# A change to a kernel

A Trainium2 kernel in raw Bass. Each change is traced through the code before it is run; then its result is given, and at the end why.

## The inputs

From the reference program:

~~~python
kernel_name = 'mk_conv_seq_d1_conv_nhwc128_r2_d59a15'
~~~

The reference program's inputs, by name, type and shape:

~~~text
x: float32 [32, 32, 32, 64]
L0_conv_ln1_g: float32 [64]
L0_conv_ln1_b: float32 [64]
L0_conv_qkv_w: float32 [64, 192]
L0_conv_qkv_b: float32 [192]
L0_conv_proj_w: float32 [64, 64]
L0_conv_proj_b: float32 [64]
L0_conv_rpb: float32 [225, 4]
L0_conv_ln2_g: float32 [64]
L0_conv_ln2_b: float32 [64]
L0_conv_fc1_w: float32 [64, 256]
L0_conv_fc1_b: float32 [256]
L0_conv_fc2_w: float32 [256, 64]
L0_conv_fc2_b: float32 [64]
~~~

## The kernel

This version passes the check below. Parts that the changes do not touch are left out, as marked.

~~~python
from contextlib import ExitStack
import numpy as np
import concourse.bass as bass
from concourse import mybir
F32, F32R, I32 = mybir.dt.float32, mybir.dt.float32r, mybir.dt.int32
ACT = mybir.ActivationFunctionType
ALU = mybir.AluOpType
AXX = mybir.AxisListType.X
P = 128
BATCH, SIDE, C = 32, 32, 64
WIN, SHIFT, HEADS = 8, 4, 4
HD = C // HEADS
N = WIN * WIN
FF = 4 * C
GI = P // SIDE
GROUPS = BATCH // GI
ROW = SIDE * C
PIECE = WIN * C
PIECES = ROW // PIECE
QUADS = (SIDE // WIN) * GI
BANK = 512
IMG = 4 * P
EPS = 1e-5
NEG = -1e9
UPPER = -(1 << 12)
def rel_pos_index():
    at = np.stack(np.meshgrid(np.arange(WIN), np.arange(WIN), indexing="ij")).reshape(2, -1)
# ... lines 28 to 55 left out
def count_of(g, s, lag):
    return (QUADS // 2) * g + (s - lag) // 2 + 1
def bank_tasks(first, last):
    k = QUADS // GI
    tasks = [(0, "K", 1), (1, "Q", 1), (3, "V", 1), (k, "K", 2), (k + 1, "Q", 2), (k + 3, "V", 2),
             (2 * k, "K", 3), (2 * k, "Q", 3), (2 * k + 3, "V", 3)]
# ... lines 62 to 68 stand in the diff
    return sorted(tasks, key=lambda task: task[0])
FIRST_TASKS = [("XT", 0), ("XT", 1), ("XT", 2), ("XT", 3), ("K", 0), ("Q", 0), ("V", 0)]
GROUP_TASKS = len(bank_tasks(False, False))
BEFORE_GROUP_1 = len(FIRST_TASKS) + len(bank_tasks(True, False))
ALL_TASKS = BEFORE_GROUP_1 + (GROUPS - 2) * GROUP_TASKS + len(bank_tasks(False, True))
assert GROUP_TASKS % 2 == 0
def place(task, groups=0):
    return task % 2, GROUP_TASKS // 2 * groups + task // 2
# ... lines 77 to 80 left out
def places(g, first, last):
    if first:
        found = {task: place(t) for t, task in enumerate(FIRST_TASKS)}
    else:
        found = {(kind, i % GI): place(BEFORE_GROUP_1 - GROUP_TASKS + t, g - 1)
                 for t, (_, kind, i) in enumerate(bank_tasks(False, False)) if i == GI}
    return found | {(kind, i): (b, n) for _, kind, i, b, n in tasks_of(g, first, last)}
# ... lines 88 to 90 left out
        for par in (1, 0):
            group(2 * k + 2 - par, par, False, False)
    group(GROUPS - 1, 1, False, True)
PARAM_COLUMNS = [("wqkv", 3 * P), ("gain", 2), ("shift", 2), ("bqkv", 3), ("bf1", 2), ("bproj", C),
                 ("bf2", 1), ("rpb", HEADS * N), ("mask", 2 * P), ("wproj", P), ("w1", 2 * P),
                 ("w2", 2 * C), ("proj", C)]
def build(nc, x_d, params_d, out_d):
    with ExitStack() as ctx:
        def sb(name, *shape, dtype=F32):
            return ctx.enter_context(nc.sbuf_tensor(name, [P, *shape], dtype))
        def sem(name):
            return ctx.enter_context(nc.semaphore(name))
        bank = [ctx.enter_context(nc.psum_tensor(f"bank{i}", [P, BANK], F32)) for i in range(8)]
        x = sb("x", GROUPS * ROW)
        xn = sb("xn", ROW)
        xT = sb("xT", GI * IMG)
        qT = [sb(f"qT{i}", IMG) for i in range(2)]
        kT = [sb(f"kT{i}", IMG) for i in range(2)]
        kX = [sb(f"kX{i}", 2 * HEADS, IMG) for i in range(2)]
# ... lines 110 to 114 left out
        recip = [sb(f"recip{i}", P) for i in range(4)]
        negmax = [sb(f"negmax{i}", 8) for i in range(4)]
        rowsum = [sb(f"rowsum{i}", 8) for i in range(4)]
        squares = [sb(f"squares{i}", PIECE) for i in range(2)]
        stat_sum = sb("stat_sum", SIDE)
        stat_mean = sb("stat_mean", SIDE)
# ... lines 121 to 126 stand in the diff
        inverse = [sb(f"inverse{i}", 2 * HEADS) for i in range(4)]
        ident = sb("ident", P)
        v_bias = sb("v_bias", P)
        y_bias = sb("y_bias", C)
        bias = [sb(f"bias{i}", BANK) for i in range(2)]
        params = sb("params", sum(width for _, width in PARAM_COLUMNS))
        def param(name):
            at = 0
# ... lines 135 to 139 left out
        w1raw = param("w1")
        w2 = param("w2").rearrange("q (t o) -> q t o", t=2)
        wproj, rpb, mask = param("wproj"), param("rpb"), param("mask")
        gain, shift, bqkv_raw, bf1_raw = (param(k) for k in ("gain", "shift", "bqkv", "bf1"))
        bproj, bf2, proj = param("bproj"), param("bf2"), param("proj")
        wqkv = sb("wqkv", 3, P)
        w1, w1_upper = sb("w1", FF), sb("w1_upper", FF)
        w1_hi, w1_lo = sb("w1_hi", FF, dtype=F32R), sb("w1_lo", FF, dtype=F32R)
        bqkv = sb("bqkv", 2)
        bf1 = sb("bf1", 2)
        xT2 = [sb(f"xT2_{i}", 2, BANK, dtype=F32R) for i in range(2)]
# ... lines 151 to 154 left out
        scores = bank[0:2]
        trans = bank[2:4]
        outs = bank[4:6]
        work = bank[6:8]
        xT2_bank, fc1_bank, fc2_bank, y2_bank = bank[0:2], bank[2:6], bank[6], bank[7]
        x_loaded, params_in = sem("x_loaded"), sem("params_in")
# ... lines 161 to 167 stand in the diff
        shifted = sem("shifted")
        probs_ready = sem("probs_ready")
        sum_ready, inverse_ready = sem("sum_ready"), sem("inverse_ready")
        recip_ready = sem("recip_ready")
        trans_ready = [sem(f"trans_ready{i}") for i in range(2)]
        trans_copied = [sem(f"trans_copied{i}") for i in range(2)]
        outs_ready = [sem(f"outs_ready{i}") for i in range(2)]
        rT_copied = [sem(f"rT_copied{i}") for i in range(2)]
        outs_taken = [sem(f"outs_taken{i}") for i in range(2)]
        work_ready = [sem(f"work_ready{i}") for i in range(2)]
        work_taken = [sem(f"work_taken{i}") for i in range(2)]
        kX_loaded = [sem(f"kX_loaded{i}") for i in range(2)]
        ln_sum, ln_mean, ln_centred = sem("ln_sum"), sem("ln_mean"), sem("ln_centred")
        ln_squares, ln_sq, ln_var = sem("ln_squares"), sem("ln_sq"), sem("ln_var")
        ln_eps, ln_rstd, xn_ready = sem("ln_eps"), sem("ln_rstd"), sem("xn_ready")
        hi_ready, parts_ready = sem("hi_ready"), sem("parts_ready")
        xT2_ready = [sem(f"xT2_ready{i}") for i in range(2)]
        xT2_copied = [sem(f"xT2_copied{i}") for i in range(2)]
# ... lines 186 to 193 stand in the diff
            for a in range(GI):
                for r0, r1, s0 in ((0, SIDE - SHIFT, SHIFT), (SIDE - SHIFT, SIDE, 0)):
                    hbm = group_dma[bass.ds(g * GI + a, 1), s0:s0 + r1 - r0]
                    yield (x[SIDE * a + r0:SIDE * a + r1, bass.ds(g * ROW, ROW)],
                           hbm.rearrange("o r c f -> (o r) (c f)"))
        @block.sync
        def _(sp):
            def load(g):
                for dst, src in rows_of(x_d, g):
                    sp.dma_start(dst, src).then_inc(x_loaded, 16)
            def spread_keys(par):
                for j in range(2 * HEADS):
                    rows = slice(HD * j, HD * (j + 1))
                    sp.dma_start(kX[par][rows, j, :], kT[par][rows, :]).then_inc(kX_loaded[par], 16)
            sp.dma_start(params[:, :], params_d).then_inc(params_in, 16)
# ... lines 209 to 218 stand in the diff
                        sp.wait_ge(work_taken[b], before + 1)
                        spread_keys(i % 2)
                        if i == 1 and load_ahead:
                            sp.wait_ge(x_loaded, 16 * COPIES * (g + 2))
                            load(g + 2)
            group(0, True, False, True)
# ... lines 225 to 228 left out
            with sp.Fori(0, GROUPS) as g:
                sp.wait_ge(out_ready, PIECES * g + PIECES)
                for src, dst in rows_of(out_d, g):
                    sp.dma_start(dst, src).then_inc(stored, 16)
            sp.wait_ge(stored, 16 * COPIES * GROUPS)
        @block.gpsimd
        def _(pool):
# ... lines 236 to 240 left out
            nc.gpsimd.affine_select(out=ident[:, :], in_=ident[:, :], compare_op=ALU.not_equal,
                                    fill=1.0, base=0, pattern=[[-1, P]], channel_multiplier=1)\
              .then_inc(pool_ready, 1)
            nc.gpsimd.memset(kX[1][:, :, :], 0.0).then_inc(zeroed, 1)
            def mean(n, u, cols):
                pool.wait_ge(ln_sum, u)
                nc.gpsimd.tensor_tensor(stat_mean[:, cols], stat_sum[:, cols], one_over_c[:, cols],
                                        ALU.mult).then_inc(ln_mean, 1)
                pool.wait_ge(ln_mean, n + 1)
            def rstd(n, u, cols):
                pool.wait_ge(ln_sq, u)
                nc.gpsimd.tensor_tensor(stat_var[:, cols], stat_sq[:, cols], eps[:, cols], ALU.add)\
                  .then_inc(ln_var, 1)
                pool.wait_ge(ln_var, n + 1)
                nc.gpsimd.tensor_tensor(stat_rstd[:, cols], stat_var[:, cols], minus_half[:, cols],
                                        ALU.pow).then_inc(ln_rstd, 1)
                pool.wait_ge(ln_rstd, n + 1)
            def centre(dst, src, c0, n):
                m = stat_mean[:, c0:c0 + n].unsqueeze(2).to_broadcast([P, n, C])
                return nc.gpsimd.tensor_tensor(dst, src.rearrange("q (a f) -> q a f", f=C), m, ALU.add)
            def scale(j):
# ... lines 262 to 276 stand in the diff
                if not isinstance(s, int) or s >= 4:
                    pool.wait_ge(parts_ready, s - 3)
                centre(xn[:, r * PIECE:(r + 1) * PIECE].rearrange("q (a f) -> q a f", f=C),
                       x[:, bass.ds(s * PIECE, PIECE)], r * WIN, WIN).then_inc(ln_centred, 1)
            def chunk_cols(j):
# ... lines 282 to 289 stand in the diff
                piece = x[:, bass.ds(g * ROW + i * PIECE, PIECE)].rearrange("q (a f) -> q a f", f=C)
                nc.gpsimd.tensor_tensor(piece, piece, y_bias[:, :].unsqueeze(1)
                                        .to_broadcast([P, WIN, C]), ALU.add)
            def group(g, par, first, last):
                for s in range(QUADS):
                    if s >= QUADS - PIECES:
                        if first and s == QUADS - PIECES:
                            pool.wait_ge(y_bias_made, 1)
                        add_y_bias(g, s - (QUADS - PIECES))
                    pool.wait_ge(negmax_ready, QUADS * g + s + 1)
                    top = negmax[s % 4][:, :].unsqueeze(2).to_broadcast([P, 8, N])
                    e = probs[s % 4][:, :].rearrange("q (a m) -> q a m", m=N)
                    nc.gpsimd.tensor_tensor(e, e, top, ALU.add).then_inc(shifted, 1)
# ... lines 303 to 329 stand in the diff
                    centre2(4 * k + d + 4, d)
            for s in range(S - 4, S - 2):
                scale2(s + 2, (s + 2) % 4)
        @block.vector
        def _(dve):
            def row_sum(src, cols, n, u):
                if not isinstance(n, int) or n:
                    dve.wait_ge(ln_mean, n)
                nc.vector.tensor_reduce(stat_sum[:, cols], src.rearrange("q (a f) -> q a f", f=C), AXX,
                                        ALU.add, negate=True).then_inc(ln_sum, 1)
            def square_sum(j, r, u):
                dve.wait_ge(ln_squares, u + 1)
# ... lines 342 to 348 stand in the diff
                dve.sem_inc(scores_taken[b], 1)
                dve.sem_inc(outs_taken[b], 1)
# ... lines 351 to 379 stand in the diff
            for j in range(PIECES):
                dve.wait_ge(ln_rstd, j + 1)
# ... lines 382 to 387 stand in the diff
                        GROUPS + (s - 3 if not isinstance(s, int) or s > 3 else 0), S + s)
            def split(s, r, par):
                dve.wait_ge(xn_ready, S + s + 1)
                if not isinstance(s, int) or s >= 2:
                    dve.wait_ge(xT2_ready[1], s - 1)
                chunk = xn[:, r * PIECE:(r + 1) * PIECE].rearrange("q (a f) -> q a f", f=C)
                hi, lo = parts[par][:, :, 0, :], parts[par][:, :, 1, :]
                nc.vector.tensor_scalar(hi.bitcast(I32), chunk.bitcast(I32), UPPER, None,
                                        ALU.bitwise_and).then_inc(hi_ready, 1)
                dve.wait_ge(hi_ready, s + 1)
                nc.vector.tensor_tensor(lo, chunk, hi, ALU.subtract).then_inc(parts_ready, 1)
            def copy_xT2(s, par):
                dve.wait_ge(xT2_ready[0], s + 1)
                nc.vector.tensor_copy(xT2[par][:, 0, :], xT2_bank[0][:, :]).then_inc(xT2_copied[0], 1)
            def group(g, par, first, last):
                tasks = tasks_of(g, first, last)
                for s in group_slots(last):
# ... lines 405 to 410 stand in the diff
                        b, fill = s % 2, (QUADS // 2) * g + s // 2
                        e = probs[s % 4]
                        dve.wait_ge(scores_ready[b], fill + 1)
                        nc.vector.tensor_tensor(e[:, :], scores[b][:, :],
                                                bias[s % 4 == 3][:, :], ALU.add)\
                          .then_inc(scores_taken[b], 1)
                        dve.wait_ge(scores_taken[b], fill + 2)
# ... lines 418 to 420 left out
                    if at := at_lag(g, s, 1, first, last):
                        q, n = at
                        dve.wait_ge(probs_ready, n)
                        nc.vector.tensor_reduce(rowsum[q % 4][:, :],
                                                probs[q % 4][:, :].rearrange("q (a m) -> q a m", m=N),
                                                AXX, ALU.add).then_inc(sum_ready, 1)
                    if at := at_lag(g, s, PV_LAG, first, last):
# ... lines 428 to 431 left out
                        dst = oT[own][:, :].rearrange("q (w c i y r) -> q i y w r c", w=2, c=WIN,
# ... lines 433 to 435 left out
                        nc.vector.tensor_tensor(dst, o, r, ALU.mult)\
                          .then_inc(outs_taken[b], 1)
                    if at := at_lag(g, s, 1, first, last):
                        q, n = at
                        dve.wait_ge(sum_ready, n)
                        nc.vector.reciprocal(inverse[q % 4][:, :], rowsum[q % 4][:, :])\
# ... lines 442 to 457 stand in the diff
                        dve.wait_ge(work_ready[b], fill + 1)
                        G = g if j >= 4 else g - 1
                        j %= 4
                        w, c0 = j // 2, (j % 2) * SHIFT
                        src = work[b][:, :].rearrange("q (c p f) -> q c p f", c=4, p=2)
                        if (w, c0) != (1, SHIFT):
                            col = WIN * w + c0 + SHIFT
                            dst = x[:, bass.ds(G * ROW, ROW)]\
                                .rearrange("q (p c f) -> q c p f", p=2, f=C)[:, col:col + SHIFT]
                            nc.vector.tensor_tensor(dst, src, dst, ALU.add)\
                              .then_inc(work_taken[b], 1)
                            continue
                        for p, col in ((0, 2 * WIN), (1, 0)):
                            dst = x[:, bass.ds(G * ROW + col * C, SHIFT * C)]\
                                .rearrange("q (c f) -> q c f", f=C)
                            done = nc.vector.tensor_tensor(dst, src[:, :, p, :], dst, ALU.add)
                        done.then_inc(work_taken[b], 1)
# ... lines 475 to 500 stand in the diff
                act.wait_ge(ln_centred, centred_u)
                if not isinstance(u, int) or u >= 2:
                    act.wait_ge(ln_sq, u - 1)
                nc.scalar.activation(squares[j % 2][:, :], xn[:, r * PIECE:(r + 1) * PIECE], ACT.Square,
                                     scale=float(C) ** -0.5).then_inc(ln_squares, 1)
            def take(kind, i, b, fill):
                act.wait_ge(work_ready[b], fill + 1)
                src, par = work[b], i % 2
                if kind == "XT":
                    p, c0 = i // 2, i % 2 * 4
                    dst = xT[:, :].rearrange("q (i p r c) -> q p c i r", p=2, r=WIN, c=WIN)
                    done = nc.scalar.activation(
                        dst[:, p, c0:c0 + 4],
                        src[:, :].rearrange("q (c i r) -> q c i r", c=4, r=WIN), ACT.Copy)
                elif kind == "Q":
                    done = nc.scalar.activation(qT[par][:, :], src[:, :], ACT.Identity,
                                                bias=bqkv[:, 0:1], scale=float(HD) ** -0.5)
                elif kind == "K":
                    done = nc.scalar.activation(kT[par][:, :], src[:, :], ACT.Identity,
                                                bias=bqkv[:, 1:2])
                elif kind == "V":
                    for p in range(2):
                        half = slice(N * p, N * (p + 1))
                        done = nc.scalar.activation(
# ... lines 525 to 532 stand in the diff
              .then_inc(params_ready, 1)
            nc.scalar.activation(bqkv[:, 0:1], bank[0][:, 0:1], ACT.Copy, scale=scale)\
# ... lines 535 to 543 stand in the diff
                act.wait_ge(xT2_ready[1], s + 1)
                nc.scalar.activation(xT2[par][:, 1, :], xT2_bank[1][:, :], ACT.Copy)\
                  .then_inc(xT2_copied[1], 1)
            def group(g, par, first, last):
                tasks = tasks_of(g, first, last)
                for s in group_slots(last):
# ... lines 550 to 559 left out
                    if at := at_lag(g, s, TR_LAG, first, last):
# ... lines 561 to 563 left out
                        nc.scalar.activation(probsT[b][:, :], trans[b][:, :], ACT.Copy)\
                          .then_inc(trans_copied[b], 1)
# ... lines 566 to 569 left out
                          .then_inc(recip_ready, 1)
                    if at := at_lag(g, s, PV_LAG, first, last):
                        b = at[0] % 2
                        act.wait_ge(outs_ready[b], count_of(g, s, PV_LAG))
                        nc.scalar.activation(rT[b][:, :], outs[b][:, P:2 * P], ACT.Copy)\
# ... lines 575 to 582 stand in the diff
            over_groups(act, group)
            def step(s, d, hid, copy, ahead, out):
                par = d % 2
                if hid:
                    for j in range(4):
                        act.wait_ge(fc1_ready, 4 * s + j + 1)
                        nc.scalar.activation(hidden[par][:, j, :], fc1_bank[j][:, :],
                                             ACT.Gelu_apprx_tanh, bias=bf1[:, j % 2:j % 2 + 1])\
                          .then_inc(gelu_done, 1)
                if copy:
                    copy_xT2(s + 1, 1 - par)
                if ahead:
                    square2(s + 3, (d + 3) % 4)
                if out:
# ... lines 597 to 604 stand in the diff
            for s in range(S - 4, S + 1):
                step(s, s % 4, s < S, s + 1 < S, s + 3 < S, True)
        @block.tensor
        def _(pe):
            def mm(out, lhsT, rhs, start=True, stop=True):
                return nc.tensor.matmul(out, lhsT, rhs, start=start, stop=stop)
            def fill(kind, i, b, before, group_par=0):
                if not isinstance(before, int) or before:
                    pe.wait_ge(work_taken[b], before)
                out = work[b]
                if kind == "XT":
                    for k in range(4):
                        jj = 4 * i + k
                        done = nc.tensor.transpose(out[:, k * P:(k + 1) * P],
                                                   xn[:, jj * P:(jj + 1) * P], ident[:, :])
                elif kind in ("Q", "K"):
                    done = mm(out[:, :], wqkv[:, "QKV".index(kind), :],
                              xT[:, i % GI * IMG:(i % GI + 1) * IMG])
                elif kind == "V":
                    for k in range(4):
                        at = i % GI * IMG + k * P
                        done = mm(out[:, k * P:(k + 1) * P], xT[:, at:at + P], wqkv[:, 2, :])
                elif kind == "Y":
                    for k in range(4):
                        jj = 4 * (i % 4) + k
                        done = mm(out[:, k * P:(k + 1) * P], oT[group_par][:, jj * P:(jj + 1) * P],
                                  wproj[:, :])
                done.then_inc(work_ready[b], 1)
            pe.wait_ge(params_in, 16)
            pe.wait_ge(pool_ready, 2)
            for t in range(3):
                mm(bank[0][:, t:t + 1], wraw[:, t, :], shift[:, 0:1], stop=False)
                mm(bank[0][:, t:t + 1], ident[:, :], bqkv_raw[:, t:t + 1], start=False)
# ... lines 638 to 652 stand in the diff
                pe.wait_ge(parts_ready, s + 1)
                for w in range(2):
                    if not isinstance(s, int) or s:
                        pe.wait_ge(xT2_copied[w], s)
                    for k in range(4):
                        done = nc.tensor.transpose(
                            xT2_bank[w][:, k * P:(k + 1) * P],
# ... lines 660 to 665 stand in the diff
                def copied(kind, i):
                    b, before = at_place[kind, i]
                    pe.wait_ge(work_taken[b], before + 1)
                for s in group_slots(last):
                    if last and s == QUADS + 1:
# ... lines 671 to 676 stand in the diff
                        if wi == 0:
                            pe.wait_ge(kX_loaded[two], 16 * KX_DMAS * (2 * g + image // 2 + 1))
                            copied("Q", image)
                        pe.wait_ge(scores_taken[b], before + 1)
                        for p in range(2):
                            at = wi * P + p * N
                            for w in range(2):
                                out = scores[b][w * N:(w + 1) * N, :]\
                                    .rearrange("q (h p m) -> q p h m", h=HEADS, p=2)[:, p]
                                done = mm(out, qT[two][:, at:at + N],
                                          kX[two][:, HEADS * w:HEADS * (w + 1), at:at + N])
                        done.then_inc(scores_ready[b], 1)
                    for ts, kind, i, b, before in tasks:
# ... lines 690 to 694 left out
                        if kind == "XT":
                            pe.wait_ge(xn_ready, PIECES * (g + 1) + i + 1)
# ... lines 697 to 705 left out
                    if at := at_lag(g, s, PV_LAG, first, last):
# ... lines 707 to 711 left out
                        pe.wait_ge(trans_copied[b], count)
                        pe.wait_ge(outs_taken[b], count)
# ... lines 714 to 721 left out
                    for ts, kind, i, b, before in tasks:
                        if ts != s or kind != "Y":
                            continue
                        if i % 4 == 0:
                            for o in range(2):
                                pe.wait_ge(outs_taken[o], (QUADS // 2) * (g + i // 4) + 1)
# ... lines 728 to 749 stand in the diff
                    pe.wait_ge(gelu_done, 4 * s)
                    if not isinstance(s, int) or s >= 2:
                        pe.wait_ge(y2T_copied, s - 1)
                    for half in range(2):
                        for w in range(2):
                            done = mm(fc2_bank[C * w:C * (w + 1), :], w2[:, half, :],
                                      hidden[1 - par][:, 2 * w + half, :], start=half == 0,
                                      stop=half == 1)
                    done.then_inc(fc2_ready, 1)
                if y:
                    pe.wait_ge(y2T_copied, s - 1)
                    if not isinstance(s, int) or s >= 3:
                        pe.wait_ge(out_ready, s - 2)
                    for k in range(4):
                        done = nc.tensor.transpose(y2_bank[:, k * P:(k + 1) * P],
# ... lines 765 to 771 stand in the diff
            for s in range(S - 4, S + 2):
                step(s, s % 2, s < S, s + 1 < S, s <= S, True)
def pack_params(ln1_g, ln1_b, qkv_w, qkv_b, proj_w, proj_b, rpb, ln2_g, ln2_b, fc1_w, fc1_b, fc2_w,
                fc2_b):
    def twice(a):
        return np.concatenate([a, a])
# ... lines 778 to 796 left out
    params = pack_params(**{name.removeprefix("L0_conv_"): np.asarray(a)
                            for name, a in inputs.items() if name != "x"})
# ... lines 799 to 805 left out
~~~

## The check

Each version is built for the chip and then run in the instruction-level simulator with its race detector on. The run must end, and the outputs must be finite and agree with the reference within bounds. A version can fail by a data race, a semaphore race, a deadlock, NaN or inf, wrong values, a read of memory that it has not written, or a refusal by the build. The simulator fills memory that was never written with NaN and refuses most reads of bytes that still belong to an earlier tile. The race detector takes semaphore waits and drains, with what follows from them, as order. Queue order serves between TensorE's matmuls and transposes, except in the row-tile case below; on another engine it does not order a compute instruction's write after an earlier compute instruction's read, whatever the distance. It also counts as data races, when nothing orders them, two engines on one PSUM bank and 32-partition quadrant, reads included; two matmuls from different row tiles of one tiling mode into one bank and quadrant; and two Pool instructions in which different Q7 cores both read or both write the same 16 partitions, the cores being counted from each operand's start partition. A wait on an engine's compute instruction covers its earlier compute instructions. Most reads of SBUF or PSUM bytes last written under another tensor's name are refused, padding included.

## Change 1, to the kernel above

~~~diff
--- before.py
+++ after.py
@@ -62,7 +62,7 @@
     if not first:
         tasks += [(PV_LAG + j, "Y", j) for j in range(4)]
     if not last:
-        tasks += [(2 * k + 3, "XT", 0), (2 * k + 3, "XT", 1), (3 * k, "XT", 2), (3 * k, "XT", 3),
+        tasks += [(2 * k + 3, "XT", 0), (3 * k, "XT", 1), (3 * k, "XT", 2), (3 * k + 1, "XT", 3),
                   (3 * k + 1, "K", GI), (3 * k + 2, "Q", GI), (3 * k + 3, "V", GI)]
     else:
         tasks += [(QUADS + 3, "Y", 4 + j) for j in range(4)]
@@ -121,6 +121,7 @@
         stat_sq = sb("stat_sq", SIDE)
         stat_var = sb("stat_var", SIDE)
         stat_rstd = sb("stat_rstd", SIDE)
+        keys_mask = sb("keys_mask", 2 * HEADS)
         minus_half = sb("minus_half", SIDE)
         one_over_c = sb("one_over_c", SIDE)
         eps = sb("eps", SIDE)
@@ -161,7 +162,8 @@
         pool_ready, zeroed = sem("pool_ready"), sem("zeroed")
         params_ready, bias_made = sem("params_ready"), sem("bias_made")
         y_bias_summed, y_bias_made = sem("y_bias_summed"), sem("y_bias_made")
-        w1_ready = sem("w1_ready")
+        w1_ready, biases_summed, keys_mask_made = (sem(k) for k in ("w1_ready", "biases_summed",
+                                                                  "keys_mask_made"))
         scores_ready = [sem(f"scores_ready{i}") for i in range(2)]
         scores_taken = [sem(f"scores_taken{i}") for i in range(2)]
         negmax_ready = sem("negmax_ready")
@@ -186,8 +188,17 @@
         fc1_ready, gelu_done = sem("fc1_ready"), sem("gelu_done")
         fc2_ready, y2T_copied = sem("fc2_ready"), sem("y2T_copied")
         y2_ready, out_ready, stored = sem("y2_ready"), sem("out_ready"), sem("stored")
+        xn_v = xn[:, :].rearrange("q (p c w f) -> q p c w f", p=2, c=WIN, w=2)
+        def first_half(G, i):
+            before = (i - 1) % PIECES
+            return (xn_v[:, before // 2, SHIFT:WIN, before % 2, :],
+                    x[:, bass.ds(G * ROW + i * PIECE, SHIFT * C)], i * WIN, SHIFT)
+        def second_half(G, i):
+            return (xn_v[:, i // 2, 0:SHIFT, i % 2, :],
+                    x[:, bass.ds(G * ROW + i * PIECE + SHIFT * C, SHIFT * C)], i * WIN + SHIFT, SHIFT)
         COPIES = SIDE // WIN * 2
         KX_DMAS = 2 * HEADS
+        KEYS_BY_ACT = 3
         S = GROUPS * PIECES
         block = ctx.enter_context(nc.Block())
         def rows_of(group_dma, g):
@@ -209,10 +220,7 @@
             load(0)
             sp.wait_ge(x_loaded, 16 * COPIES)
             load(1)
-            b, before = places(0, True, False)["K", 0]
             sp.wait_ge(zeroed, 2)
-            sp.wait_ge(work_taken[b], before + 1)
-            spread_keys(0)
             def group(g, first, last, load_ahead):
                 for s, kind, i, b, before in tasks_of(g, first, last):
                     if kind == "K":
@@ -262,15 +270,9 @@
                 chunk = xn[:, j * PIECE:(j + 1) * PIECE].rearrange("q (a f) -> q a f", f=C)
                 r = stat_rstd[:, j * WIN:(j + 1) * WIN].unsqueeze(2).to_broadcast([P, WIN, C])
                 nc.gpsimd.tensor_tensor(chunk, chunk, r, ALU.mult).then_inc(xn_ready, 1)
-            xn_v = xn[:, :].rearrange("q (p c w f) -> q p c w f", p=2, c=WIN, w=2)
             def centre_piece(G, i):
-                before = (i - 1) % PIECES
-                at = G * ROW + i * PIECE
-                half = SHIFT * C
-                centre(xn_v[:, before // 2, SHIFT:WIN, before % 2, :], x[:, bass.ds(at, half)],
-                       i * WIN, SHIFT)
-                centre(xn_v[:, i // 2, 0:SHIFT, i % 2, :], x[:, bass.ds(at + half, half)],
-                       i * WIN + SHIFT, SHIFT).then_inc(ln_centred, 1)
+                centre(*first_half(G, i))
+                centre(*second_half(G, i)).then_inc(ln_centred, 1)
             def centre2(s, r):
                 cols = slice(r * WIN, (r + 1) * WIN)
                 mean(GROUPS + s, S + s + 1, cols)
@@ -282,8 +284,8 @@
                 return slice(j * WIN, (j + 1) * WIN)
             every = slice(0, SIDE)
             mean(0, PIECES, every)
-            for i in range(PIECES):
-                centre_piece(0, i)
+            centre_piece(0, 0)
+            centre(*first_half(0, 1)).then_inc(ln_centred, 1)
             for j in range(PIECES):
                 rstd(j, j + 1, chunk_cols(j))
             def add_y_bias(g, i):
@@ -303,27 +305,23 @@
                     u = PIECES * (g + 1)
                     for i in ln_pieces("centre", s):
                         if last:
-                            if i < 3:
-                                centre2(i, i)
+                            centre2(i, i)
                             continue
                         if i == 0:
                             mean(g + 1, u + PIECES, every)
                         centre_piece(g + 1, i)
                     for j in ln_pieces("rstd", s):
-                        if not last:
-                            rstd(u + j, u + j + 1, chunk_cols(j))
-                        elif j == 0:
-                            rstd(u, u + 1, chunk_cols(0))
+                        rstd(u + j, u + j + 1, chunk_cols(j))
                     for j in ln_pieces("scale", s):
-                        if not last or j == 0:
-                            scale(j)
+                        scale(j)
             over_groups(pool, group)
             def scale2(s, r):
                 rstd(S + s, S + s + 1, chunk_cols(r))
                 scale(r)
-            for s in range(-1, 4):
-                scale2(s + 2, (s + 2) % 4)
-                centre2(s + 4, (s + 4) % 4)
+            for s in range(4):
+                if s >= 2:
+                    scale2(s + 2, (s + 2) % 4)
+                centre2(s + 4, s)
             with pool.Fori(1, S // 4 - 1) as k:
                 for d in range(4):
                     scale2(4 * k + d + 2, (d + 2) % 4)
@@ -342,7 +340,6 @@
                 nc.vector.tensor_reduce(stat_sq[:, r * WIN:(r + 1) * WIN],
                                         squares[j % 2][:, :].rearrange("q (a f) -> q a f", f=C),
                                         AXX, ALU.add).then_inc(ln_sq, 1)
-            nc.vector.memset(kX[0][:, :, :], 0.0)
             nc.vector.memset(vX[0][:, :, :], 0.0)
             nc.vector.memset(vX[1][:, :, :], 0.0).then_inc(zeroed, 1)
             for b in range(2):
@@ -351,29 +348,25 @@
             dve.wait_ge(x_loaded, 16 * COPIES)
             for i in range(PIECES):
                 row_sum(x[:, i * PIECE:(i + 1) * PIECE], slice(i * WIN, (i + 1) * WIN), 0, i)
+            dve.wait_ge(ln_mean, 1)
+            for half, i in ((second_half, 1), (first_half, 2), (second_half, 2), (first_half, 3),
+                            (second_half, 3)):
+                dst, src, c0, n = half(0, i)
+                done = nc.vector.tensor_tensor(
+                    dst, src.rearrange("q (a f) -> q a f", f=C),
+                    stat_mean[:, c0:c0 + n].unsqueeze(2).to_broadcast([P, n, C]), ALU.add)
+                if half == second_half and i > 1:
+                    done.then_inc(ln_centred, 1)
             dve.wait_ge(params_in, 16)
             for t in range(3):
                 last = nc.vector.tensor_scalar(wqkv[:, t, :], wraw[:, t, :], gain[:, 0:1], None,
                                                ALU.mult)
             last.then_inc(params_ready, 1)
-            nc.vector.tensor_scalar(w1[:, :], w1raw[:, :], gain[:, 1:2], None, ALU.mult)\
-              .then_inc(w1_ready, 1)
-            for v in range(2):
-                r = rpb[:, :].rearrange("q (h m) -> q h m", h=HEADS).unsqueeze(2)\
-                    .to_broadcast([P, HEADS, 2, N])
-                m = mask[:, v * P:(v + 1) * P].rearrange("q (p m) -> q p m", p=2).unsqueeze(1)\
-                    .to_broadcast([P, HEADS, 2, N])
-                nc.vector.tensor_tensor(bias[v][:, :].rearrange("q (h p m) -> q h p m", h=HEADS, p=2),
-                                        r, m, ALU.add).then_inc(bias_made, 1)
             for j in range(PIECES):
                 square_sum(j, j, j)
-            dve.wait_ge(w1_ready, 1)
-            nc.vector.tensor_scalar(w1_upper[:, :].bitcast(I32), w1[:, :].bitcast(I32), UPPER, None,
-                                    ALU.bitwise_and).then_inc(w1_ready, 1)
-            dve.wait_ge(w1_ready, 2)
-            nc.vector.tensor_copy(w1_hi[:, :], w1_upper[:, :])
-            nc.vector.tensor_tensor(w1_lo[:, :], w1[:, :], w1_upper[:, :], ALU.subtract)\
-              .then_inc(w1_ready, 1)
+            dve.wait_ge(pool_ready, 2)
+            nc.vector.tensor_reduce(keys_mask[:, :], ident[:, :].rearrange("q (j d) -> q j d", d=HD),
+                                    AXX, ALU.add).then_inc(keys_mask_made, 1)
             dve.wait_ge(y_bias_summed, 1)
             nc.vector.tensor_tensor(y_bias[:, :], outs[1][:, 0:C], bproj[:, :], ALU.add)\
               .then_inc(y_bias_made, 1)
@@ -382,6 +375,29 @@
                 chunk = xn[:, j * PIECE:(j + 1) * PIECE].rearrange("q (a f) -> q a f", f=C)
                 r = stat_rstd[:, j * WIN:(j + 1) * WIN].unsqueeze(2).to_broadcast([P, WIN, C])
                 nc.vector.tensor_tensor(chunk, chunk, r, ALU.mult).then_inc(xn_ready, 1)
+                if j >= 2:
+                    continue
+                r = rpb[:, :].rearrange("q (h m) -> q h m", h=HEADS).unsqueeze(2)\
+                    .to_broadcast([P, HEADS, 2, N])
+                m = mask[:, j * P:(j + 1) * P].rearrange("q (p m) -> q p m", p=2).unsqueeze(1)\
+                    .to_broadcast([P, HEADS, 2, N])
+                nc.vector.tensor_tensor(bias[j][:, :].rearrange("q (h p m) -> q h p m", h=HEADS, p=2),
+                                        r, m, ALU.add).then_inc(bias_made, 1)
+            dve.wait_ge(keys_mask_made, 1)
+            b, before = places(0, True, False)["K", 0]
+            dve.wait_ge(work_taken[b], before + 1)
+            for j in range(KEYS_BY_ACT, 2 * HEADS):
+                nc.vector.tensor_scalar(kX[0][:, j, :], kT[0][:, :], keys_mask[:, j:j + 1], None,
+                                        ALU.mult).then_inc(kX_loaded[0], 16)
+            nc.vector.tensor_scalar(w1[:, :], w1raw[:, :], gain[:, 1:2], None, ALU.mult)\
+              .then_inc(w1_ready, 1)
+            dve.wait_ge(w1_ready, 1)
+            nc.vector.tensor_scalar(w1_upper[:, :].bitcast(I32), w1[:, :].bitcast(I32), UPPER, None,
+                                    ALU.bitwise_and).then_inc(w1_ready, 1)
+            dve.wait_ge(w1_ready, 2)
+            nc.vector.tensor_copy(w1_hi[:, :], w1_upper[:, :])
+            nc.vector.tensor_tensor(w1_lo[:, :], w1[:, :], w1_upper[:, :], ALU.subtract)\
+              .then_inc(w1_ready, 1)
             dve.wait_ge(bias_made, 2)
             def sum2(s, r):
                 row_sum(x[:, bass.ds(s * PIECE, PIECE)], slice(r * WIN, (r + 1) * WIN),
@@ -405,6 +421,8 @@
                     if last and s == QUADS - 1:
                         dve.wait_ge(scores_ready[s % 2], (QUADS // 2) * (g + 1))
                         split(0, 0, 0)
+                    if last and s == QUADS:
+                        split(1, 1, 1)
                     if last and s == QUADS + 2:
                         copy_xT2(0, 0)
                     if s < QUADS:
@@ -442,16 +460,14 @@
                           .then_inc(inverse_ready, 1)
                     for i in ln_pieces("sum", s):
                         if last:
-                            if i < 3:
-                                sum2(i, i)
+                            sum2(i, i)
                             continue
                         if i == 0:
                             dve.wait_ge(x_loaded, 16 * COPIES * (g + 2))
                         row_sum(x[:, bass.ds((g + 1) * ROW + i * PIECE, PIECE)],
                                 slice(i * WIN, (i + 1) * WIN), g + 1, PIECES * (g + 1) + i)
                     for j in ln_pieces("square_sum", s):
-                        if not last or j < 2:
-                            square_sum(j, j, PIECES * (g + 1) + j)
+                        square_sum(j, j, PIECES * (g + 1) + j)
                     for ts, kind, j, b, fill in tasks:
                         if ts != s or kind != "Y":
                             continue
@@ -475,26 +491,27 @@
             over_groups(dve, group)
             for b in range(2):
                 dve.wait_ge(work_taken[b], (ALL_TASKS + 1 - b) // 2)
-            def step(s, par, d, copy, add, ahead):
-                if ahead >= 4:
+            def step(s, d, sums, copy, squares_sum, halves, add):
+                par = d % 2
+                if sums:
                     sum2(s + 4, d)
                 if copy:
                     copy_xT2(s + 1, 1 - par)
-                if ahead >= 3:
+                if squares_sum:
                     square_sum((d + 3) % 4, (d + 3) % 4, S + s + 3)
-                if ahead >= 2:
+                if halves:
                     split(s + 2, (d + 2) % 4, par)
                 if add:
                     dve.wait_ge(y2_ready, s - 1)
                     dst = x[:, bass.ds((s - 2) * PIECE, PIECE)]
                     nc.vector.tensor_tensor(dst, y2_bank[:, :], dst, ALU.add).then_inc(out_ready, 1)
-            for s in range(-1, 4):
-                step(s, s % 2, s % 4, s >= 0, s >= 2, 4)
+            for s in range(4):
+                step(s, s, True, True, s >= 1, True, s >= 2)
             with dve.Fori(1, S // 4 - 1) as k:
                 for d in range(4):
-                    step(4 * k + d, d % 2, d, True, True, 4)
+                    step(4 * k + d, d, True, True, True, True, True)
             for s in range(S - 4, S + 2):
-                step(s, s % 2, s % 4, s + 1 < S, True, S - 1 - s)
+                step(s, s % 4, False, s + 1 < S, s + 3 < S, s + 2 < S, True)
         @block.scalar
         def _(act):
             def square(j, r, u, centred_u):
@@ -525,8 +542,7 @@
                             vX[par][half, :, HD * p:HD * (p + 1)],
                             src[half, :].rearrange("q (a d) -> q a d", d=HD), ACT.Copy)
                 done.then_inc(work_taken[b], 1)
-            act.wait_ge(params_in, 16)
-            act.wait_ge(params_ready, 2)
+            act.wait_ge(biases_summed, 1)
             scale = float(HD) ** -0.5
             nc.scalar.activation(bqkv[:, 1:2], bank[0][:, 1:2], ACT.Copy).then_inc(params_ready, 1)
             nc.scalar.activation(v_bias[:, :], bank[0][:, 2:3].to_broadcast([P, P]), ACT.Copy)\
@@ -535,9 +551,16 @@
               .then_inc(params_ready, 1)
             nc.scalar.activation(bf1[:, :], bank[0][:, 3:5], ACT.Copy).then_inc(params_ready, 1)
             for j in range(PIECES):
-                square(j, j, j, PIECES if j == 3 else j + 2)
+                square(j, j, j, PIECES)
             for t, (kind, i) in enumerate(FIRST_TASKS):
-                take(kind, i, t % 2, t // 2)
+                b, before = place(t)
+                take(kind, i, b, before)
+                if kind == "K":
+                    act.wait_ge(keys_mask_made, 1)
+                    act.wait_ge(work_taken[b], before + 1)
+                    for j in range(KEYS_BY_ACT):
+                        nc.scalar.activation(kX[0][:, j, :], kT[0][:, :], ACT.Copy,
+                                             scale=keys_mask[:, j:j + 1]).then_inc(kX_loaded[0], 16)
             def square2(s, r):
                 square(r, r, S + s, S + s + 1)
             def copy_xT2(s, par):
@@ -575,8 +598,7 @@
                           .then_inc(rT_copied[b], 1)
                     for j in ln_pieces("square", s):
                         if last:
-                            if j < 2:
-                                square2(j, j)
+                            square2(j, j)
                             continue
                         square(j, j, PIECES * (g + 1) + j,
                                PIECES * (g + 1) + (PIECES if j == 3 else j + 2))
@@ -597,8 +619,8 @@
                     act.wait_ge(fc2_ready, s)
                     nc.scalar.activation(y2T[1 - par][:, :], fc2_bank[:, :], ACT.Identity,
                                          bias=bf2[:, 0:1]).then_inc(y2T_copied, 1)
-            for s in range(-1, 4):
-                step(s, s % 4, s >= 0, s >= 0, True, s >= 1)
+            for s in range(4):
+                step(s, s, True, True, s >= 1, s >= 1)
             with act.Fori(1, S // 4 - 1) as k:
                 for d in range(4):
                     step(4 * k + d, d, True, True, True, True)
@@ -638,15 +660,19 @@
             for t in range(2):
                 mm(bank[0][:, 3 + t:4 + t], w1raw[0:C, t * P:(t + 1) * P], shift[0:C, 1:2], stop=False)
                 done = mm(bank[0][:, 3 + t:4 + t], ident[:, :], bf1_raw[:, t:t + 1], start=False)
-            done.then_inc(params_ready, 1)
-            pe.wait_ge(params_ready, 6)
+            done.then_inc(biases_summed, 1)
+            def warm(n):
+                for _ in range(n):
+                    mm(trans[0][:, :], ident[:, :], params[:, 0:BANK])
+            pe.wait_ge(params_ready, 5)
             mm(outs[1][:, 0:C], v_bias[:, :], proj[:, :]).then_inc(y_bias_summed, 1)
             for t, (kind, i) in enumerate(FIRST_TASKS):
                 if kind == "K":
                     pe.wait_ge(work_taken[1], t // 2)
                 if kind == "XT":
+                    warm(2 if i == 0 else 1)
                     pe.wait_ge(xn_ready, i + 1)
-                fill(kind, i, t % 2, t // 2)
+                fill(kind, i, *place(t))
             pe.wait_ge(zeroed, 2)
             pe.wait_ge(y_bias_made, 1)
             def transpose_parts(s, par):
@@ -660,6 +686,17 @@
                             xT[:, (8 * par + 2 * k + w) * P:(8 * par + 2 * k + w + 1) * P],
                             ident[:, :])
                     done.then_inc(xT2_ready[w], 1)
+            def fc1(s, par):
+                for j in range(4):
+                    w, half = j // 2, j % 2
+                    if half == 0:
+                        pe.wait_ge(xT2_copied[w], s + 1)
+                    if not isinstance(s, int) or s:
+                        pe.wait_ge(gelu_done, 4 * s + j - 3)
+                    cols = slice(half * P, (half + 1) * P)
+                    mm(fc1_bank[j][:, :], w1_hi[:, cols], xT2[par][:, w, :], stop=False)
+                    mm(fc1_bank[j][:, :], w1_lo[:, cols], xT2[par][:, w, :], start=False)\
+                        .then_inc(fc1_ready, 1)
             def group(g, par, first, last):
                 tasks = tasks_of(g, first, last)
                 at_place = places(g, first, last)
@@ -671,6 +708,12 @@
                         for b in range(2):
                             pe.wait_ge(scores_taken[b], (QUADS // 2) * GROUPS + 1)
                         transpose_parts(0, 0)
+                    if last and s == QUADS + 3:
+                        for b in range(2):
+                            pe.wait_ge(trans_copied[b], (QUADS // 2) * GROUPS)
+                            pe.wait_ge(outs_taken[b], (QUADS // 2) * GROUPS + 1)
+                        pe.wait_ge(w1_ready, 3)
+                        fc1(0, 0)
                     if s < QUADS:
                         image, wi = divmod(s, 4)
                         two, b, before = image % 2, s % 2, (QUADS // 2) * g + s // 2
@@ -728,22 +771,10 @@
                         fill(kind, i, b, before, par if i >= 4 else 1 - par)
             over_groups(pe, group)
             for b in range(2):
-                pe.wait_ge(trans_copied[b], (QUADS // 2) * GROUPS)
-                pe.wait_ge(outs_taken[b], (QUADS // 2) * GROUPS + 1)
                 pe.wait_ge(work_taken[b], (ALL_TASKS + 1 - b) // 2)
-            pe.wait_ge(w1_ready, 3)
             def step(s, par, f1, xt, f2, y):
                 if f1:
-                    for j in range(4):
-                        w, half = j // 2, j % 2
-                        if half == 0:
-                            pe.wait_ge(xT2_copied[w], s + 1)
-                        if not isinstance(s, int) or s:
-                            pe.wait_ge(gelu_done, 4 * s + j - 3)
-                        cols = slice(half * P, (half + 1) * P)
-                        mm(fc1_bank[j][:, :], w1_hi[:, cols], xT2[par][:, w, :], stop=False)
-                        mm(fc1_bank[j][:, :], w1_lo[:, cols], xT2[par][:, w, :], start=False)\
-                            .then_inc(fc1_ready, 1)
+                    fc1(s, par)
                 if xt:
                     transpose_parts(s + 1, 1 - par)
                 if f2:
@@ -765,7 +796,7 @@
                                                    y2T[par][:, k * P:(k + 1) * P], ident[:, :])
                     done.then_inc(y2_ready, 1)
             for s in range(4):
-                step(s, s % 2, True, True, s >= 1, s >= 2)
+                step(s, s % 2, s >= 1, True, s >= 1, s >= 2)
             with pe.Fori(1, S // 4 - 1) as k:
                 for d in range(4):
                     step(4 * k + d, d % 2, True, True, True, True)
~~~

### Trace

1. Hunks in order.
- bank_tasks: XT 1, 2, 3 move from slots 11, 12, 12 to 12, 12, 13 (`xT`, `xn`, work banks).
- New `keys_mask`, 8 columns; new semaphores `biases_summed`, `keys_mask_made`; helpers `first_half`, `second_half`.
- sync: the image 0 `spread_keys(0)` goes.
- Pool: initial centring shrinks; last-group piece limits go; the prologue is re-cut.
- DVE: memset of `kX[0]` removed; centring, mask, `kX[0]` products added; `bias` and `w1` work moved; `split(1)` enters the last group; `step` is re-cut.
- ACT: waits on `biases_summed`; three `kX[0]` products; all four `square2` in the last group.
- PE: `warm` into `trans[0]`; `fc1(0, 0)` at slot QUADS+3.

2. Does the task move disturb the places? The sorted order around it is V3 (11), XT0 (11), XT1, XT2 (12), XT3, K4 (13), Q4 (14), V4 (15). That is the old order, so bank and fill numbers are unchanged. XT waits `xn_ready` at the same or a later slot than before, which cannot make it wait for later work. K4 now shares slot 13 with XT3.

3. Can K4 wait for an ACT copy stuck behind PE's slot 13? PE issues the slot's scores, then tasks, then transposes. In ACT's printed group the code from the TR_LAG block on has no room for `take`, so it lies in the omitted lines ahead of that block. What can precede it needs scores, DVE and Pool work up to slot 13, whose PE inputs are already issued. No cycle is visible; the exact wait for K4 is left out.

4. Do the start semaphores still sum? `params_ready` now has one DVE increment (wqkv) and four ACT increments: 5, matching `pe.wait_ge(params_ready, 5)`. ACT reads `bank[0]` after `biases_summed` 1, which is on the last bias matmul. `zeroed` keeps one Pool and one DVE printed increment against 2. ACT's dropped `params_in` wait follows through PE, which waits 16 first.

5. Initial centring. Pool does both halves of piece 0 and the first half of piece 1, incrementing `ln_centred` twice. DVE does second 1, first 2, second 2 (inc), first 3, second 3 (inc): total 4. Every ACT square waits `PIECES` = 4, and an engine's later increment on a compute instruction covers its earlier compute instructions. Destinations: first(0,2) is `xn_v[:, 0, 4:8, 1]`, second(0,1) is `xn_v[:, 0, 0:4, 1]`; they are disjoint from Pool's. DVE waits `ln_mean` 1 before reading `stat_mean`. Could Pool overwrite `stat_mean` for group 1 too early? `mean(1, ...)` waits `ln_sum` 8, and those DVE sums follow. DVE's later in-place scaling follows its own writes by way of `ln_centred`, ACT, `ln_squares`. Closed.

6. `keys_mask`: ident viewed as 8 blocks of 16, summed, gives 1 exactly on partitions 16j to 16j+15. DVE waits `pool_ready` 2 first and `keys_mask_made` 1 before its own read; ACT waits it too. K0 is task 4: bank 0, before 2, so both wait `work_taken[0]` 3. Increments there are XT0, XT2, K0, hence the third is K0's. Each product writes all 128 partitions and 512 columns, so zeros off the diagonal replace the removed memset. Products 0..2 by ACT and 3..7 by DVE add 8 × 16 = 128, the first wait of PE.

7. Can image 2 overwrite `kT[0]` under DVE's reads, or its DMAs satisfy image 0's wait? PE fills K2 at slot 4, after waiting `kX_loaded[0]` ≥ 128 at slot 0. ACT's K2 copy waits that fill, and sync waits the copy. Both hazards close. ACT's pointer `scale` is an SBUF [P, 1] operand, which the Trainium skill allows for ACTIVATE. The compute increment of 16, on a semaphore that DMAs later also increment, is unusual: the skill's DMA page asks for a dedicated semaphore that is 0 at first DMA use. No printed line refuses it, and the count and order are right.

8. Deadlock at the start? DVE's chain is centre, wqkv, square sums, mask, `y_bias`, scales, keys. `y_bias_summed` needs `params_ready` 5, given before. ACT finishes its squares before its takes. PE's K0 needs XT copies only. DVE's keys need K0's copy. V0 waits `work_taken[0]` 3. The chain is acyclic.

9. `warm` writes `trans[0]`, bank 2, from `ident` and 512 of the 1546 loaded columns. Nobody else uses bank 2 then; TensorE writes in queue order, and later transposes overwrite it. `w1` still increments `w1_ready` three times with its two waits.

10. Last group. `ln_mean` stands at 8 after the first groups; `sum2(0..3)` wait 8. `centre2(3, 3)` needs `ln_sum` S+4 and no split, as its `xn` quarter was last read by group 6's XT. `rstd(u+j)` has u = 32 = S. ACT squares, DVE square sums and Pool scales now all cover j = 0..3. Pool's prologue then gives centre 4, 5, scale 4, centre 6, scale 5, centre 7; the loop starts with scale 6, centre 8. DVE starts square sums at 4 in step 1, and ACT starts `square2(4)` at step 1. `split(2)` is in step 0. No index is skipped or repeated. At the end sums stop, square sums run to 31, splits to 31.

11. `split(1, 1, 1)` writes the `parts[1]` half that PE transposes out of `xT`. Who still reads `xT`? V3 at slot 11. `split(0)` already waited `scores_ready[1]` = 64, the slot 15 score, which covers it. `xn_ready` S+2 is Pool's scale 1. Closed.

12. `fc1(0, 0)` at slot 19 precedes the PV block of its slot and waits `outs_taken` 65. Is the last PV issued by then? That needs PV_LAG ≤ 3; its definition is left out. V2 at slot k+3 = 7 overwrites `vX[0]` and is filled ahead of slot 7's PV; PV of quad 3, at slot 3+PV_LAG, must come earlier in the passing code. That gives lag 3, so the last PV is at slot 18. One initial plus 64 makes 65; `trans_copied` reaches 64.

13. Other waits there: `xT2_copied` 1 comes from transposes at slot 17 and DVE's copy at 18; ACT's copy is left out but needs only slot 17. DVE's `outs_taken` follows the normalising read. The Y fills after `fc1` use banks 6 and 7, and the `work_taken` waits still precede fc2. ACT's gelu may now run beside Y's reads of `oT`; `hidden`'s definition is left out, and nothing printed makes it overlap `oT`.

14. PE step 0 skips fc1, transposes parts 1 (`parts_ready` 2), DVE copies, step 1 runs fc1(1) with `gelu_done` 1. Pool's centre 6 waits `parts_ready` 3 from step 0. No cycle appears.

15. No fault is found. The riskiest new access is the early `fc1` into banks 2 to 5, closed by `pe.wait_ge(outs_taken[b], (QUADS // 2) * GROUPS + 1)` with the inferred lag of 3. The remaining doubts are the compute increments of 16 and the left-out lines. The forecast is a pass.

Verdict before the run: it passes the check (chance of passing: 83 in 100).

### Result

The version passed the check.

## Why change 1 passed

A near version failed with a data race:

~~~text
PsumBankConflict: PSUM bank conflict (core 0): DVE READ(bank6) and the earlier Activation READ(bank6) both use PSUM bank 6, partitions 0-31, and nothing orders them: the earlier instruction is Activation instruction #13 and engine DVE is only synchronized with Activation instructions through #12.
Prior Instruction I-2486 : ACT Activation out=[dt.float32@kX0_set:[[4096, 128], [1, 512]]] in=[dt.float32@bank6_set:[[512, 128], [1, 512]], dt.float32@keys_bias_set:[[8, 128], [1, 1]], dt.float32@keys_mask_set:[[8, 128], [1, 1]], 0] func=ActivationFunctionType.Identity  update:S[kX_loaded0]+=16
[cut]
~~~

From that version to this one (the hunks that bear on the fault; 5 others are left out):

~~~diff
--- before.py
+++ after.py
@@ -387,10 +384,10 @@
                 nc.vector.tensor_tensor(bias[j][:, :].rearrange("q (h p m) -> q h p m", h=HEADS, p=2),
                                         r, m, ALU.add).then_inc(bias_made, 1)
+            dve.wait_ge(keys_mask_made, 1)
             b, before = places(0, True, False)["K", 0]
-            dve.wait_ge(work_ready[b], before + 1)
-            for j in range(HEADS, 2 * HEADS):
-                nc.vector.tensor_scalar(kX[0][:, j, :], work[b][:, :], keys_mask[:, j:j + 1],
-                                        keys_bias[:, j:j + 1], ALU.mult, ALU.add)\
-                  .then_inc(kX_loaded[0], 16)
+            dve.wait_ge(work_taken[b], before + 1)
+            for j in range(KEYS_BY_ACT, 2 * HEADS):
+                nc.vector.tensor_scalar(kX[0][:, j, :], kT[0][:, :], keys_mask[:, j:j + 1], None,
+                                        ALU.mult).then_inc(kX_loaded[0], 16)
             nc.vector.tensor_scalar(w1[:, :], w1raw[:, :], gain[:, 1:2], None, ALU.mult)\
               .then_inc(w1_ready, 1)
@@ -558,14 +555,11 @@
             for t, (kind, i) in enumerate(FIRST_TASKS):
                 b, before = place(t)
-                if kind != "K":
-                    take(kind, i, b, before)
-                    continue
-                act.wait_ge(keys_ready, 2)
-                act.wait_ge(work_ready[b], before + 1)
-                for j in range(HEADS):
-                    nc.scalar.activation(kX[0][:, j, :], work[b][:, :], ACT.Identity,
-                                         bias=keys_bias[:, j:j + 1], scale=keys_mask[:, j:j + 1])\
-                      .then_inc(kX_loaded[0], 16)
-                act.sem_inc(work_taken[b], 1)
+                take(kind, i, b, before)
+                if kind == "K":
+                    act.wait_ge(keys_mask_made, 1)
+                    act.wait_ge(work_taken[b], before + 1)
+                    for j in range(KEYS_BY_ACT):
+                        nc.scalar.activation(kX[0][:, j, :], kT[0][:, :], ACT.Copy,
+                                             scale=keys_mask[:, j:j + 1]).then_inc(kX_loaded[0], 16)
             def square2(s, r):
                 square(r, r, S + s, S + s + 1)
~~~

The image 0 keys are the most exposed place: eight `kX[0]` products are shared between ACT (three) and DVE (five), from one source. Here the source is SBUF. `take` copies `work[0]` (bank 6) into `kT[0]` once, on ACT. Both engines then wait `work_taken[b], before + 1`, which is 3: XT0, XT2 and K0 each add one. Only after that do they multiply `kT[0]` by a `keys_mask` column, so `kT[0]` is complete and bank 6 has no reader among the products.

The near version took the products straight from `work[b]`, after `work_ready`, on ACT and DVE alike. The message names bank 6, partitions 0-31, an ACT read writing `kX0` with `keys_bias` and `keys_mask`, and a DVE read that nothing orders with it. The DVE instruction is cut; it is likely one of the four `tensor_scalar` products. The rule comes from the check and the message: two engines on one PSUM bank and quadrant race, reads included. The Trainium skill's PSUM page agrees: ScalarE-read with VectorE-read raised `PSUM_COLLISION` on trn2. Neither version was run on a chip.

The eight increments of 16 make the 128 that PE waits for.

The trace in hindsight. The forecast was right. Step 6 decided it, with the mask, the wait for 3 and the sum of 128; step 7 adds that `kT[0]` is not overwritten early. Neither says that the products avoid PSUM, and step 15 ranks `fc1` as riskiest instead.

Step 1 is false in "XT 1, 2, 3 move": XT 2 stays at slot 12; only XT 1 and XT 3 move.

Steps 3, 12 and 13 rest on left-out lines; the lag of 3 is a guess from V2's slot. The pass settles, for the simulator, that the early `fc1` neither hangs nor races, and that increments of 16 from compute engines are accepted there.

To carry over. When work on one matmul result is split between ACT and DVE, check whether both read the PSUM bank itself: two reads of one bank and quadrant need an order. One copy to SBUF, waited for by both engines, removes the conflict here.
